# A change to a kernel

A Trainium2 kernel in raw Bass. Each change is traced through the code before it is run; then its result is given, and at the end why.

## The inputs

From the reference program:

~~~python
kernel_name = 'mk_hybrid_d1_jaxref_r8_27f811'
~~~

The reference program's inputs, by name, type and shape:

~~~text
L0_attn_a_x: float32 [8, 256, 128]
L0_attn_a_w_in_g: float32 [384, 128]
L0_attn_a_b_in_g: float32 [384]
L0_attn_a_w_out_g: float32 [128, 128]
L0_attn_a_b_out_g: float32 [128]
L0_attn_a_w_in_l: float32 [384, 128]
L0_attn_a_b_in_l: float32 [384]
L0_attn_a_w_out_l: float32 [128, 128]
L0_attn_a_b_out_l: float32 [128]
L0_attn_a_w_f: float32 [128, 256]
L0_attn_a_b_f: float32 [128]
L0_attn_b_w_qkv: float32 [128, 512]
L0_attn_b_b_qkv: float32 [512]
L0_attn_b_w_g: float32 [128, 256]
L0_attn_b_b_g: float32 [256]
L0_attn_b_w_p: float32 [256, 128]
L0_attn_b_b_p: float32 [128]
L0_ffn_cn_w1: float32 [128, 128]
L0_ffn_cn_b1: float32 [128]
L0_ffn_cn_w2: float32 [128, 64]
L0_ffn_cn_b2: float32 [64]
L0_ffn_cn_w3: float32 [64, 32]
L0_ffn_cn_b3: float32 [32]
L0_ffn_cn_w4: float32 [32, 1]
L0_ffn_cn_b4: float32 [1]
L0_ffn_gc_w1: float32 [128, 64]
L0_ffn_gc_b1: float32 [64]
L0_ffn_gc_w2: float32 [64, 32]
L0_ffn_gc_b2: float32 [32]
L0_ffn_gc_w3: float32 [32, 1]
L0_ffn_gc_b3: float32 [1]
L0_ffn_adaptive_range: float32 [1]
~~~

## The kernel

This version passes the check below. Parts that the changes do not touch are left out, as marked.

~~~python
from contextlib import ExitStack
import concourse.bass as bass
from concourse import mybir
F32 = mybir.dt.float32
F32R = mybir.dt.float32r
ALU = mybir.AluOpType
ACT = mybir.ActivationFunctionType
AX_X = mybir.AxisListType.X
P = 128
BATCH, SEQ, E = 8, 256, 128
TOK = BATCH * SEQ
TILES = TOK // P
UT = 512
# ... lines 14 to 16 left out
AH, AD = 16, 8
AG, AJ = 4, 4
WIN = 16
# ... lines 20 to 23 left out
    at, out = 0, {}
    for name, width in spec:
# ... lines 26 to 28 left out
W_ATT, W_ATT_N = columns([
    ("in_l", 3 * E), ("in_g", 3 * E), ("b_in_l", 2), ("b_in_g", 2),
    ("out_g", E), ("out_l", E), ("f_g", E), ("f_l", E), ("b_v_g", P), ("b_v_l", P), ("b_out_g", P), ("b_out_l", P), ("b_f", E)])
W_REST, W_REST_N = columns([
# ... lines 33 to 37 left out
CONST, CONST_N = columns([
    ("ident", P), ("cos_q", SEQ), ("sin_q", SEQ), ("cos_k", SEQ), ("sin_k", SEQ),
    ("heads", 2 * E), ("causal", P), ("mean", 32), ("spread", 4 * P), ("centre", P), ("sign", 1)])
class Chain:
    def __init__(self, eng, sem):
        self.eng, self.sem, self.n = eng, sem, 0
    def after(self, ins):
        self.n += 1
        ins.then_inc(self.sem, 1)
        self.eng.wait_ge(self.sem, self.n)
def layernorm_buffers(nc, ctx):
    sb = lambda name, shape: ctx.enter_context(nc.sbuf_tensor(f"ln_{name}", shape, F32))
    return {"xn": sb("xn", [P, TILES, E]), "xt": sb("xt", [P, TOK]), "stats": sb("stats", [P, TILES, 6]),
            "mv": sb("mv", [P, TILES, 2]), "std": sb("std", [P, TILES]), "rstd": sb("rstd", [P, TILES]),
            "shift": sb("shift", [P, TILES]),
            "eps": sb("eps", [P, 1])}
class LayerNorm:
    def __init__(self, nc, ctx, mem, tag):
        def sem(name):
            return ctx.enter_context(nc.semaphore(f"{tag}_{name}"))
        self.nc, self.x_res, self.bank = nc, mem["x_res"], None
        self.ident = mem["const"][:, CONST["ident"][0]:CONST["ident"][0] + P]
        ln = mem["ln"]
        self.xn, self.xt, self.stats, self.mv = ln["xn"], ln["xt"], ln["stats"], ln["mv"]
        self.std, self.rstd, self.shift, self.eps = ln["std"], ln["rstd"], ln["shift"], ln["eps"]
# ... lines 63 to 90 left out
    def normalise_on_vector(self, dve, chain, u):
# ... lines 92 to 95 left out
        for i in range(TPU * u, TPU * (u + 1)):
            nc.vector.tensor_scalar(self.xn[:, i, :], self.x_res[:, i, :], self.mv[:, i, 0:1],
                                    self.rstd[:, i:i + 1], ALU.subtract, ALU.mult).then_inc(self.xn_ready, 1)
# ... lines 99 to 108 left out
    def copy(self, act, u):
        act.wait_ge(self.turned, u + 1)
        self.nc.scalar.copy(self.xt[:, UT * u:UT * (u + 1)], self.bank(u)[:, :]).then_inc(self.xt_ready, 1)
KINDS = "lg"
A_UNITS = 2 * UNITS
BATCHES = TOK // SEQ
HALVES = 2 * BATCHES
HT = UT // 2
EARLY = ("proj",)
def unit_of(v):
    return 2 * (v // 4) + v % 2
def kind_of(v):
# ... lines 121 to 127 stand in the diff
    for p in range(1, UNITS):
        add(p - 1, 0, ("normalise", p), ("xt", p))
# ... lines 130 to 135 stand in the diff
        add(v + 1, 1, ("evac", v))
    for b in range(BATCHES):
        add(2 * b + 2, 1, ("o_store", b))
        add(2 * b + 2, 3, ("o_load", b))
        add(2 * b + 3, 2, ("r_store", b))
# ... lines 141 to 149 stand in the diff
            ev.append(("load", v + 3))
# ... lines 151 to 157 stand in the diff
            extra = more.pop((v, c), [])
# ... lines 159 to 164 stand in the diff
    tail = [ev_ for key in sorted(more) for ev_ in more[key]]
    last = UNITS - 1
    early = [("next_stats", p) for p in range(last)] + [("next_norm", p) for p in range(last)]
    early += [("next_xt", p) for p in range(last)]
    at = tail.index(("evac", HALVES - 1)) + 1
    ev += tail[:at] + early + tail[at:] + [("next_stats", last), ("next_norm", last), ("next_xt", last)]
    return ev, chunks, banks
def attention_stage(nc, mem, dram, x_in, ln, ln_next):
    events, chunks, banks = attention_events()
    first_chunk = [sum(chunks[:v]) for v in range(HALVES + 1)]
    first_bank = [sum(banks[:v]) for v in range(HALVES + 1)]
    keys = []
    for e in events:
        if e[0] == "weights":
            keys += [("w", "g"), ("w", "l"), ("bias",)]
        elif e[0] in ("xt", "proj", "max", "shift", "fuse", "next_xt"):
            keys.append(e)
    use = {key: n for n, key in enumerate(keys)}
    mine = [key for key in keys if key[0] not in ("xt", "next_xt")]
    filled = {key: n + 1 for n, key in enumerate(mine)}
    with ExitStack() as ctx:
        def sb(name, shape, dt=F32):
            return ctx.enter_context(nc.sbuf_tensor(name, shape, dt))
        def ps(name, shape):
            return ctx.enter_context(nc.psum_tensor(name, shape, F32))
        def sem(name):
            return ctx.enter_context(nc.semaphore(name))
        x_res, wa, const = mem["x_res"], mem["w_att"], mem["const"]
        qbd = [sb(f"a_qbd{i}", [P, AG, AJ, UT], F32R) for i in range(2)]
        kst = [sb(f"a_kst{i}", [P, AG, UT], F32R) for i in range(2)]
        vx = [sb(f"a_vx{i}", [P, TPU, AH, 32]) for i in range(4)]
# ... lines 196 to 202 stand in the diff
        o_val = sb("a_o_val", [P, UT])
# ... lines 204 to 210 stand in the diff
        work = [ps(f"a_work{i}", [P, 512]) for i in range(3)]
        pv_bank = [ps(f"a_pv{i}", [P, 512]) for i in range(2)]
        ln.bank = lambda u: work[use[("xt", u)] % 3]
        ln_next.bank = lambda u: work[use[("next_xt", u)] % 3]
        xt = ln.xt
        x_loaded = [sem(f"x_loaded{p}") for p in range(UNITS)]
        ident_loaded, w_loaded, w_out_loaded, aux_set = (
            sem(n) for n in ("ident_loaded", "w_loaded", "w_out_loaded", "aux_set"))
        eps_set = sem("eps_set")
        zeroed = sem("zeroed")
        zeroed_too = sem("zeroed_too")
        w_ready = sem("w_ready")
        bias_ready = sem("bias_ready")
# ... lines 224 to 229 stand in the diff
        v_ready = sem("v_ready")
        ml_ready = sem("ml_ready")
        mrow_ready = sem("mrow_ready")
        mrow_placed = sem("mrow_placed")
# ... lines 234 to 244 left out
        col = lambda name: slice(W_ATT[name][0], sum(W_ATT[name]))
        def in_bank(eng, key):
            eng.wait_ge(work_mm, filled[key])
            return work[use[key] % 3]
        def read(key):
            kind = key[0]
            if kind == "proj":
                _, u, part = key
                return {"k": (lo_ready, 2 * u + 1), "q": (lo_ready, 2 * u + 2), "v": (v_ready, u + 1)}[part]
            if kind == "w":
                return w_ready, 1 + "gl".index(key[1])
            if kind == "bias":
                return bias_ready, 1
# ... lines 258 to 267 stand in the diff
            load_x = lambda p: sp.dma_start(x_res[:, TPU * p:TPU * (p + 1), :], x_tiles[:, TPU * p:TPU * (p + 1), :]
                                            ).then_inc(x_loaded[p], 16)
            load_x(0)
            sp.dma_start(const[:, 0:P], dram["const"][:, 0:P]).then_inc(ident_loaded, 16)
            first = W_ATT["out_g"][0]
            sp.dma_start(wa[:, 0:first], dram["w_att"][:, 0:first]).then_inc(w_loaded, 16)
            for p in range(1, UNITS):
                load_x(p)
            for kind in range(2):
                for which in range(2):
                    dst = dram["parts"][kind][which].rearrange("(h r) t -> h r t", r=32)[:, 24:32, :]
                    src = dram["aux"][kind, which]
                    sp.dma_start(dst, bass.AP(src.tensor, src.offset, [[0, AH], [UT, 8], [1, UT]])
                                 ).then_inc(aux_set, 16)
            for e in events:
                if e[0] == "proj" and e[2] != "v":
                    _, u, k = e
                    n = "kq".index(k)
                    if u >= 2 and n == 0:
                        for b in range(2):
                            sp.wait_ge(qk_loaded[2 * b + u % 2], 80 * (u // 2))
                    sp.wait_ge(hi_ready, 2 * u + n + 1)
                    sp.wait_ge(lo_ready, 2 * u + n + 1)
# ... lines 291 to 295 left out
                elif e[0] == "load":
# ... lines 297 to 299 left out
                    sp.wait_ge(parts_stored, 96 * (u + 1))
                    if v < 4:
                        sp.wait_ge(aux_set, 64)
                        sp.wait_ge(zeroed, 2 if u else 1)
                        sp.wait_ge(zeroed_too, 1)
                    else:
                        sp.wait_ge(st_ready, 2 * first_chunk[v - 3])
                    sp.dma_start(kst[u % 2][:, :, cols].bitcast(F32),
                                 dram["parts"][u % 2][0].rearrange("(g p) t -> p g t", p=P)[:, :, cols]
                                 ).then_inc(qk_loaded[v % 4], 16)
                    queries = dram["parts"][u % 2][1].rearrange("(g j r) t -> j r g t", g=AG, j=AJ)
                    for j in range(AJ):
                        sp.dma_start(qbd[u % 2][32 * j:32 * j + 32, :, j, cols].bitcast(F32),
# ... lines 313 to 324 stand in the diff
                elif e[0] == "o_store":
                    b = e[1]
                    sp.wait_ge(o_evacuated, 2 * b + 2)
                    if b >= 1:
                        sp.wait_ge(val_loaded, 32 * b)
                        sp.wait_ge(den_loaded, 32 * b)
                    sp.dma_start(dram["o"].rearrange("a p t -> p a t"), o_raw[:, :, :]).then_inc(o_stored, 16)
                elif e[0] == "o_load":
                    b = e[1]
                    sp.wait_ge(o_stored, 16 * (b + 1))
                    if b >= 1:
                        sp.wait_ge(o_scaled, b)
                    o, part = dram["o"].tensor, UT // 8
                    for dst, at, rows in ((den[0:96, :], 24 * UT, [[32 * UT, AJ], [UT, 3], [1, UT]]),
                                          (den[96:P, :], (P + 27) * UT, [[32 * UT, AJ], [part, 8], [1, part]])):
                        sp.dma_start(dst, bass.AP(o, at, rows)).then_inc(den_loaded, 16)
                    for dst, at, n in ((o_val[0:96, :], 0, 24), (o_val[96:P, :], P * UT, 8)):
                        sp.dma_start(dst, bass.AP(o, at, [[32 * UT, AJ], [UT, n], [1, UT]])).then_inc(val_loaded, 16)
                elif e[0] == "r_store":
                    b = e[1]
                    sp.wait_ge(rec_ready, b + 1)
                    if b >= 1:
                        sp.wait_ge(rec_loaded, 16 * b)
                    sp.dma_start(dram["r"], rec[:, :]).then_inc(r_stored, 16)
                elif e[0] == "r_load":
                    b = e[1]
                    sp.wait_ge(r_stored, 16 * (b + 1))
                    sp.dma_start(o_rec[:, :], bass.AP(dram["r"].tensor, 0, [[UT, AH], [0, 8], [1, UT]])
                                 ).then_inc(rec_loaded, 16)
# ... lines 354 to 359 stand in the diff
                nc.gpsimd.memset(vx[i][:, :, :, :], 0.0).then_inc(pool_chain, 1)
                pool.wait_ge(pool_chain, 1 + i)
                for g in range(AG):
                    last = nc.gpsimd.memset(vx[i][:, :, 4 * g:4 * g + 4, 24 + g], 1.0)
                last.then_inc(zeroed, 1)
            for e in events:
                if e[0] == "biases":
                    pool.wait_ge(bias_ready, 1)
                    pool.wait_ge(ln.xn_ready, TILES)
# ... lines 369 to 381 stand in the diff
            chain = Chain(dve, dve_chain)
            nc.vector.memset(qbd[0][:, 0:2, :, :].bitcast(F32), 0.0).then_inc(zeroed_too, 1)
            for p in range(UNITS):
                dve.wait_ge(x_loaded[p], 16)
# ... lines 386 to 391 stand in the diff
                elif e[0] == "next_stats":
                    dve.wait_ge(x_done, 2 * e[1] + 2)
                    ln_next.statistics(chain, e[1])
                elif e[0] == "next_norm":
                    ln_next.normalise_on_vector(dve, chain, e[1])
                elif e[0] == "proj" and e[2] != "v":
                    _, u, k = e
                    bank = in_bank(dve, e)
                    dve.wait_ge(hi_ready, 2 * u + "kq".index(k) + 1)
                    if u >= 1:
                        dve.wait_ge(parts_stored, 96 * u)
                    at = W_ATT["b_in_" + kind_of(u)][0] + (1 if k == "k" else 0)
                    nc.vector.scalar_tensor_tensor(
                        out=lo[k][:, :], in0=bank[:, :], scalar=wa[:, at:at + 1],
                        in1=hi[k][:, :].bitcast(F32), op0=ALU.add, op1=ALU.subtract).then_inc(lo_ready, 1)
                elif e[0] == "weights":
                    bank = in_bank(dve, ("bias",))
                    dve.wait_ge(w_out_loaded, 16)
                    nc.vector.tensor_tensor(bias[:, :], bank[:, 0:E], wa[:, col("b_f")], ALU.add).then_inc(bias_ready, 1)
# ... lines 411 to 429 stand in the diff
                    dve.wait_ge(den_loaded, 32 * (b + 1))
                    if b >= 1:
                        dve.wait_ge(r_stored, 16 * b)
                    nc.vector.reciprocal(rec[:, :], den[:, :]).then_inc(rec_ready, 1)
                elif e[0] == "fuse":
# ... lines 435 to 438 left out
                    nc.vector.tensor_tensor(xs, bank[:, 0:SEQ], xs, ALU.add).then_inc(x_done, 1)
        @block.scalar
        def _(act):
# ... lines 442 to 444 left out
            for e in events:
                if e[0] == "xt":
# ... lines 447 to 451 left out
                elif e[0] == "proj" and e[2] != "v":
                    _, u, k = e
                    bank = in_bank(act, e)
                    if u == 0:
                        act.wait_ge(w_loaded, 16)
                    else:
# ... lines 458 to 463 stand in the diff
                    u = e[1]
                    bank = in_bank(act, e)
                    act.wait_ge(zeroed, 3 + u % 4)
                    if u >= 4:
                        act.wait_ge(pv_done, first_chunk[4 * (u // 2 - 2) + 2 + u % 2 + 1])
                    for g in range(AG):
                        off = 8 * (g % 3)
                        ins = nc.scalar.copy(
                            vx[u % 4][:, :, 4 * g:4 * g + 4, off:off + 8],
                            bank[:, :].rearrange("p (t g j d) -> p t g j d", t=TPU, g=AG, j=AJ)[:, :, g, :, :])
# ... lines 474 to 478 left out
                elif e[0] == "shift":
# ... lines 480 to 483 left out
                    nc.scalar.copy(mrow[:, :], bank[0:32, 0:HT]).then_inc(mrow_ready, 1)
# ... lines 485 to 493 left out
                elif e[0] == "evac":
                    v = e[1]
                    at = HT * (v % 2)
# ... lines 497 to 499 left out
                    nc.scalar.copy(o_raw[:, :, at:at + HT], pv_bank[v % 2][:, :].rearrange("p (a t) -> p a t", a=2)
                                   ).then_inc(o_evacuated, 1)
        @block.tensor
        def _(pe):
            def fill(key):
                n = use[key]
# ... lines 506 to 511 stand in the diff
                if c == 0 and half == 0:
                    pe.wait_ge(mrow_placed, 64 * (v + 1))
                if m >= 3:
                    pe.wait_ge(probs_ready, m - 2)
                q, k, out = qbd[u % 2], kst[u % 2], st[m % 3]
                if kind_of(v) == "g":
                    g, kt = c // 2, c % 2
                    at = HT * b + P * kt
                    pairs = q[:, g, 2 * half:2 * half + 2, HT * b:HT * (b + 1)]
# ... lines 521 to 553 left out
            pe.wait_ge(ident_loaded, 16)
            for e in events:
# ... lines 556 to 561 left out
                elif e[0] == "proj":
                    _, u, part = e
# ... lines 564 to 566 left out
                    first = UT * (u // 2)
# ... lines 568 to 574 left out
                    ins.then_inc(work_mm, 1)
                elif e[0] == "weights":
                    pe.wait_ge(w_out_loaded, 16)
                    for k in "gl":
                        bank = fill(("w", k))
                        pe.matmul(bank[:, 0:E], wa[:, col("out_" + k)], wa[:, col("f_" + k)], start=True, stop=True
                                  ).then_inc(work_mm, 1)
                    bank = fill(("bias",))
                    pe.wait_ge(w_ready, 2)
                    for n, k in enumerate("gl"):
                        pe.matmul(bank[:, 0:E], wa[:, col("b_out_" + k)], wa[:, col("f_" + k)],
                                  start=(n == 0), stop=False)
                        ins = pe.matmul(bank[:, 0:E], wa[:, col("b_v_" + k)], w_out[k][:, :],
                                        start=False, stop=(n == 1))
                    ins.then_inc(work_mm, 1)
                elif e[0] == "max":
# ... lines 591 to 606 stand in the diff
                    bank = fill(e)
                    pe.wait_ge(ml_ready, v + 1)
                    for t in range(2):
                        src = ml[:, AJ * t:AJ * (t + 1), :, :].rearrange("p j r g -> p (j r g)").bitcast(F32)
                        ins = pe.transpose(bank[0:32, P * t:P * (t + 1)], src, ln.ident)
                    ins.then_inc(work_mm, 1)
# ... lines 613 to 616 left out
                elif e[0] == "fuse":
                    b = e[1]
                    bank = fill(e)
                    pe.wait_ge(o_scaled, b + 1)
# ... lines 621 to 627 stand in the diff
HANDED = (2, 3)
def coupled_events(retention_follows):
    def slot(i, n, k, m):
        c, d = 2 * k, 2 * k + 1
        ev = [("tanh", c, m), ("tanh", d, m), ("l2", i, n), ("zc", k, m), ("c", c, m), ("c", d, m), ("zcopy", k, m)]
        ev += [("q", c), ("q", d)] if m == 0 else []
        ev += [("g2", i, n), ("l3", i, n), ("acc", c, m), ("acc", d, m), ("g3", i, n), ("g1", c, m + 1)]
        ev += [("z", i, n) if n < CYCLES - 1 else ("zc", i, n), ("g1", d, m + 1)]
        return ev
    ev = [("a", 0), ("a", 1), ("g1", 0, 0), ("g1", 1, 0), ("ctx",), ("l2", 0, 0), ("a", 2), ("glob", 0), ("g2", 0, 0),
# ... lines 638 to 647 left out
def coupled_stage(nc, mem, tag, out, ln, ln_next):
    events = coupled_events(ln_next is not None)
# ... lines 650 to 653 left out
    with ExitStack() as ctx:
        def sb(name, shape):
            return ctx.enter_context(nc.sbuf_tensor(f"{tag}_{name}", shape, F32))
        def ps(name, shape):
            return ctx.enter_context(nc.psum_tensor(f"{tag}_{name}", shape, F32))
        def sem(name):
            return ctx.enter_context(nc.semaphore(f"{tag}_{name}"))
        x_res, w, const = mem["x_res"], mem["w_rest"], mem["const"]
# ... lines 662 to 709 left out
        def _(sp):
# ... lines 711 to 713 left out
            if out is not None:
                for u in range(UNITS):
                    sp.wait_ge(x_done, u + 1)
# ... lines 717 to 719 left out
                sp.wait_ge(stored, 16 * UNITS)
            sp.wait_ge(xp_loaded, 32)
        @block.vector
        def _(dve):
            chain = Chain(dve, dve_chain)
            TT, TS = nc.vector.tensor_tensor, nc.vector.tensor_scalar
            dve.wait_ge(mem["rest_loaded"], 32)
# ... lines 727 to 729 left out
            TS(c1m[:, :], wcol("c1"), sign, -1.0, ALU.mult, ALU.mult).then_inc(small_ready, 1)
            for e in events:
# ... lines 732 to 739 left out
                elif e == ("c", 0, 0):
                    dve.wait_ge(small_ready, 1)
                    dve.wait_ge(glob_act, 3)
                    TS(k0[:, :], tg[:, :], k7[:, 0:1], 0.1, ALU.mult, ALU.add).then_inc(k0_ready, 1)
                    dve.wait_ge(k0_ready, 1)
                if e[0] == "c":
# ... lines 746 to 753 left out
                    TT(u_sb[n][t][:, :], c_sb[t][:, :], moved, ALU.mult).then_inc(u_ready, 1)
# ... lines 755 to 767 left out
                elif e[0] == "poly":
# ... lines 769 to 784 left out
                    TT(s[:, 5, :], s[:, 1, :], s[:, 0, :], ALU.add).then_inc(ab_ready, 1)
# ... lines 786 to 795 left out
                elif e[0] == "add":
# ... lines 797 to 800 left out
                    TT(x_res[:, tiles, :], x_res[:, tiles, :], axn[:, tiles, :], ALU.add).then_inc(x_done, 1)
# ... lines 802 to 807 left out
        def _(act):
            act.wait_ge(mem["rest_loaded"], 32)
# ... lines 810 to 863 left out
        def _(pe):
            pe.wait_ge(mem["rest_loaded"], 32)
            for e in events:
# ... lines 867 to 899 left out
                elif e[0] == "z":
                    _, i, n = e
                    pe.wait_ge(g3_ready, done[("g3", i, n)])
                    for t in (2 * i, 2 * i + 1):
                        own = slice(32 * t, 32 * t + 32)
# ... lines 905 to 907 left out
                elif e[0] == "zc":
# ... lines 909 to 912 left out
                    for k in range(TPU):
                        for t in (2 * i, 2 * i + 1):
                            own = slice(32 * t, 32 * t + 32)
# ... lines 916 to 918 left out
                elif e[0] == "acc":
# ... lines 920 to 923 left out
                    pe.matmul(pa[t][:, :], (c1s, c1m)[n][:, :], u_sb[n][t][:, :], start=False, stop=True,
                              skip_group_check=True).then_inc(acc_mm, 1)
# ... lines 926 to 930 left out
HG = 2
# ... lines 932 to 934 left out
def retention_events():
# ... lines 936 to 938 left out
    ev = [("in", "w_v"), ("in", "b_v")]
# ... lines 940 to 942 left out
    for u in range(UNITS + 1):
        after = {}
        if u > 0:
            after = {0: [("var", u - 1)], 1: [("rec", u - 1)] + [("next_norm", u - 2)] * (u > 1),
# ... lines 947 to 963 left out
def retention_stage(nc, mem, ln, ln_next):
    with ExitStack() as ctx:
        def sb(name, shape):
            return ctx.enter_context(nc.sbuf_tensor(f"r_{name}", shape, F32))
        def ps(name, shape):
            return ctx.enter_context(nc.psum_tensor(f"r_{name}", shape, F32))
        def sem(name):
            return ctx.enter_context(nc.semaphore(f"r_{name}"))
        x_res, w, const = mem["x_res"], mem["w_rest"], mem["const"]
# ... lines 973 to 979 left out
        qbd = sb("qbd", [P, 2, TOK])
# ... lines 981 to 993 left out
        events = retention_events()
        start = events.index(("biases",))
        first = [e[1:] if e[0] == "in" else e for e in events[:start] if e[0] in ("in", "xt")]
# ... lines 997 to 1000 left out
        later = []
# ... lines 1002 to 1010 left out
        before, last_in = {}, {}
        for key in keys:
# ... lines 1013 to 1015 left out
        filled = {key: n + 1 for n, key in enumerate(mine)}
        ln.bank = lambda u: wide[place[("xt", u)]]
        ln_next.bank = lambda u: wide[place[("next_xt", u)]]
        centred = sem("centred")
        work_mm = sem("work_mm")
# ... lines 1021 to 1041 left out
        def in_bank(eng, key):
            eng.wait_ge(work_mm, filled[key])
# ... lines 1044 to 1057 left out
        def _(pool):
            for e in events:
                if e[0] == "rot":
# ... lines 1061 to 1063 left out
                    nc.gpsimd.tensor_tensor(rot[k][:, UT * u:UT * (u + 1)], turned[n][0][:, :], turned[n][1][:, :],
                                            ALU.add).then_inc(rot_ready, 1)
# ... lines 1066 to 1070 left out
                elif e[0] == "evac":
# ... lines 1072 to 1075 left out
                    if u > 0:
                        pool.wait_ge(work_mm, filled[("proj", u - 1)])
                    nc.gpsimd.tensor_tensor(gated[hg][:, :], o_sb[hg][:, :], gate[:, hg, UT * u:UT * (u + 1)],
                                            ALU.mult).then_inc(swish_ready, 1)
        @block.vector
        def _(dve):
            chain = Chain(dve, dve_chain)
# ... lines 1083 to 1085 left out
            for h in range(2):
                nc.vector.tensor_reduce(parity[:, h:h + 1], by_head[:, h, :, 0], AX_X, ALU.add).then_inc(parity_ready, 1)
            for e in events:
# ... lines 1089 to 1091 left out
                elif e[0] == "in" and e[1][0] in "qk":
# ... lines 1093 to 1098 left out
                    nc.vector.scalar_tensor_tensor(
                        out=turned[n][i][:, :].rearrange("p (b t) -> p b t", b=2),
                        in0=bank[:, :].rearrange("p (b t) -> p b t", b=2), scalar=wcol("b" + key),
                        in1=again(ccol(("cos_", "sin_")[i] + k), 2), op0=ALU.add, op1=ALU.mult).then_inc(part_ready, 1)
                elif e[0] == "in" and e[1][0] == "v":
# ... lines 1104 to 1107 left out
                    nc.vector.tensor_tensor(val[:, i:i + 2, :], bank[:, :].rearrange("p (t v) -> p t v", t=2),
                                            again(b_v[:, :], 2), ALU.add).then_inc(val_ready, 1)
                elif e[0] == "u":
# ... lines 1111 to 1114 left out
                    nc.vector.tensor_tensor(kv[u % 2][:, :, :], bank[:, :].rearrange("p (t v) -> p t v", t=2),
                                            again(ccol("heads"), 2), ALU.mult).then_inc(kv_ready, 1)
                elif e[0] == "s":
# ... lines 1118 to 1122 left out
                    nc.vector.tensor_tensor(masked[n % 3][:, :, :, :, :].rearrange("p a t h i -> p (a t h) i"),
                                            s_bank[n % 2][:, :, :, :, :].rearrange("p a t h i -> p (a t h) i"),
                                            again(ccol("causal"), 8), ALU.mult).then_inc(masked_ready, 1)
                elif e[0] == "rec":
                    u = e[1]
                    dve.wait_ge(std_ready, u + 1)
                    if u > 0:
                        dve.wait_ge(work_mm, filled[("spread", u - 1, HG - 1)])
# ... lines 1131 to 1139 left out
                elif e[0] == "proj":
# ... lines 1141 to 1144 left out
                    nc.vector.tensor_tensor(xs, bank[:, :], xs, ALU.add).then_inc(x_done, 1)
# ... lines 1146 to 1150 left out
        def _(act):
# ... lines 1152 to 1156 left out
            for e in events:
# ... lines 1158 to 1173 left out
                elif e[0] == "kt":
                    bank = in_bank(act, e)
                    if e[1] >= 2:
                        act.wait_ge(work_mm, filled[("u", e[1] - 2)])
                    nc.scalar.copy(ktok[e[1] % 2][:, :, :].rearrange("p a b -> p (a b)"), bank[:, 0:2 * P]
                                   ).then_inc(ktok_ready, 1)
                elif e[0] == "evac":
# ... lines 1181 to 1183 left out
                    if u > 0:
                        act.wait_ge(swish_ready, n - 1)
                        act.wait_ge(work_mm, filled[("var", u - 1)])
                    nc.scalar.activation(sq[hg][:, :], o_bank[hg][:, :], ACT.Square).then_inc(sq_ready, 1)
                    nc.scalar.copy(o_sb[hg][:, :], o_bank[hg][:, :]).then_inc(o_ready, 1)
                elif e[0] == "var":
# ... lines 1190 to 1193 left out
                    nc.scalar.activation(std[:, :], bank[:, 0:SEQ], ACT.Sqrt, bias=ln.eps[:, 0:1]).then_inc(std_ready, 1)
# ... lines 1195 to 1199 left out
        def _(pe):
# ... lines 1201 to 1204 left out
            for e in events:
                if e[0] == "in" and e[1] in ("w_v", "b_v"):
# ... lines 1207 to 1211 left out
                    ins.then_inc(work_mm, 1)
# ... lines 1213 to 1240 left out
                elif e[0] == "s":
# ... lines 1242 to 1252 left out
                    for t in range(2):
                        at = UT * u + P * (2 * pair + t)
                        for a in range(2):
                            rows = slice(64 * hg + 32 * a, 64 * hg + 32 * a + 32)
# ... lines 1257 to 1297 left out
                elif e[0] == "spread":
                    u = e[1]
                    banks = [fill(e + (hg,)) for hg in range(HG)]
                    pe.wait_ge(rec_ready, u + 1)
                    for b in range(2):
                        for hg in range(HG):
                            own = slice(64 * hg, 64 * hg + 64)
# ... lines 1305 to 1321 left out
def build(nc, ins, out):
    parts = nc.dram_tensor("scratch_parts", (2, 2, AH * 32, UT), F32, kind="Internal").ap()
    dram = dict(ins)
    dram["parts"] = [[parts[kind, which] for which in range(2)] for kind in range(2)]
    dram["o"] = nc.dram_tensor("scratch_o", (2, P, UT), F32, kind="Internal").ap()
    dram["r"] = nc.dram_tensor("scratch_r", (P, AH * UT // P), F32, kind="Internal").ap()
    with ExitStack() as ctx:
        mem = {
            "x_res": ctx.enter_context(nc.sbuf_tensor("x_res", [P, TILES, E], F32)),
            "w_att": ctx.enter_context(nc.sbuf_tensor("w_att", [P, W_ATT_N], F32)),
            "w_rest": ctx.enter_context(nc.sbuf_tensor("w_rest", [P, W_REST_N], F32)),
            "const": ctx.enter_context(nc.sbuf_tensor("const", [P, CONST_N], F32)),
            "rest_loaded": ctx.enter_context(nc.semaphore("rest_loaded")),
        }
        mem["ln"] = layernorm_buffers(nc, ctx)
        ln = [LayerNorm(nc, ctx, mem, f"ln{i}") for i in range(4)]
# ... lines 1338 to 1341 left out
def _constants():
# ... lines 1343 to 1366 left out
    const = np.zeros((P, CONST_N), np.float32)
    def put(name, a):
        at, n = CONST[name]
# ... lines 1370 to 1388 left out
        at, n = spec[name]
# ... lines 1390 to 1392 left out
def kernel(**inputs):
# ... lines 1394 to 1400 left out
    spread = lambda v: np.broadcast_to(v[None, :], (P, v.shape[0]))
    order = np.arange(E).reshape(AG, AJ, AD)
    rows = np.concatenate([order[:3].transpose(1, 0, 2).reshape(-1), order[3].reshape(-1)])
# ... lines 1404 to 1421 left out
    rest = _pack(W_REST, W_REST_N, {
# ... lines 1423 to 1431 left out
    aux, const = _constants()
    nc = _bacc.Bacc("TRN2", target_bir_lowering=False, num_devices=1)
    arrays = {"x": a["a_x"].reshape(TOK, E), "w_att": att, "w_rest": rest, "aux": aux, "const": const}
    ins = {n: nc.dram_tensor("in_" + n, v.shape, F32, kind="ExternalInput").ap() for n, v in arrays.items()}
# ... lines 1436 to 1439 left out
~~~

## The check

Each version is built for the chip and then run in the instruction-level simulator with its race detector on. The run must end, and the outputs must be finite and agree with the reference within bounds. A version can fail by a data race, a semaphore race, a deadlock, NaN or inf, wrong values, a read of memory that it has not written, or a refusal by the build. The simulator fills memory that was never written with NaN and refuses most reads of bytes that still belong to an earlier tile.

## Change 1, to the kernel above

~~~diff
--- before.py
+++ after.py
@@ -121,7 +121,7 @@
     return KINDS[v % 2]
 def attention_events():
     chunks = [8 if kind_of(v) == "g" else 4 for v in range(HALVES)]
-    banks = [16 if kind_of(v) == "g" else 8 for v in range(HALVES)]
+    banks = [16 if kind_of(v) == "g" else 2 for v in range(HALVES)]
     maxima = lambda v: [("max", v, n) for n in range(banks[v])]
     more = {}
     add = lambda v, c, *ev: more.setdefault((v, c), []).extend(ev)
@@ -130,6 +130,9 @@
         for n, part in enumerate("kqv"):
             add(4 * (p - 1), 1 + n, ("proj", 2 * p, part))
             add(4 * (p - 1) + 1, 3 + n, ("proj", 2 * p + 1, part))
+    for v in range(4, HALVES, 2):
+        add(v - 3, 0, ("diagonal", v))
+    add(12, 2, ("rest",))
     add(1, 4, ("weights",))
     add(3, 2, ("biases",))
     for v in range(HALVES):
@@ -141,9 +144,9 @@
         add(2 * b + 3, 4, ("r_load", b))
         add(2 * b + 3, 6, ("scale", b))
         add(2 * b + 4, 2, ("fuse", b))
-    ev = [("xt", 0)] + [("proj", 0, part) for part in "kqv"] + [("load", 0)]
-    ev += [("proj", 1, part) for part in "kqv"] + [("load", 1), ("load", 2)]
-    ev += maxima(0) + [("minus", 0), ("shift", 0)] + maxima(1) + [("minus", 1), ("shift", 1)]
+    ev = [("xt", 0)] + [("proj", 0, part) for part in "kq"] + [("diagonal", 0), ("proj", 0, "v"), ("load", 0)]
+    ev += [("proj", 1, part) for part in "kq"] + maxima(0) + [("minus", 0), ("proj", 1, "v"), ("shift", 0), ("diagonal", 2)]
+    ev += [("load", 1), ("load", 2)]
     for v in range(HALVES):
         spread = maxima(v + 2) if v + 2 < HALVES else []
         if v + 3 < HALVES:
@@ -151,7 +154,9 @@
         ev += [("st", v, 0, 0), ("st", v, 0, 1)]
         for c in range(chunks[v]):
             ev += [("exp", v, c, 0), ("exp", v, c, 1)]
-            ahead = spread[c * len(spread) // chunks[v]:(c + 1) * len(spread) // chunks[v]]
+            ahead = spread[2 * c:2 * c + 2]
+            if v == 0:
+                ahead = ahead + maxima(1)[(0, 2, 7, 12)[c]:(2, 7, 12, 16)[c]]
             if c + 1 < chunks[v]:
                 ahead = ahead[:1] + [("st", v, c + 1, 0)] + ahead[1:] + [("st", v, c + 1, 1)]
             ev += ahead
@@ -159,6 +164,8 @@
             ev += [e for e in extra if e[0] in EARLY]
             ev.append(("pv", v, c))
             ev += [e for e in extra if e[0] not in EARLY]
+        if v == 0:
+            ev += [("minus", 1), ("shift", 1)]
         if spread:
             ev.append(("minus", v + 2))
             more.setdefault((v + 1, 0), []).insert(0, ("shift", v + 2))
@@ -196,7 +203,12 @@
         probs = [sb(f"a_probs{i}", [P, 1024]) for i in range(4)]
         hi = {k: sb(f"a_{k}hi", [P, UT], F32R) for k in "kq"}
         lo = {k: sb(f"a_{k}lo", [P, UT], F32R) for k in "kq"}
-        mx = sb("a_mx", [P, 2 * AJ, AG])
+        later = lambda name, first, n: mem[name][:, first:first + n]
+        kbd = later("w_rest", 0, AH // 2 * HT).rearrange("p (h t) -> p h t", h=AH // 2)
+        q_of = [later("const", P + UT * i, UT).rearrange("p (n w t) -> p n w t", w=2, t=WIN) for i in range(2)]
+        k_all = later("const", P + 2 * UT, UT)
+        in_head, own_head = sb("a_in_head", [P, AH]), sb("a_own_head", [P, AH // 2])
+        mx, mx_l = sb("a_mx", [P, 2 * AJ, AG]), sb("a_mx_l", [P, 2, AH])
         ml = sb("a_ml", [P, 2 * AJ, 2, AG], F32R)
         mrow = sb("a_mrow", [32, HT], F32R)
         o_raw = sb("a_o_raw", [P, 2, UT])
@@ -204,7 +216,7 @@
         den = sb("a_den", [P, AH * UT // P])
         rec = sb("a_rec", [P, AH * UT // P])
         o_rec = sb("a_o_rec", [P, UT])
-        o_nrm = [sb(f"a_o_nrm{i}", [P, UT]) for i in range(2)]
+        o_nrm = sb("a_o_nrm", [P, UT])
         w_out = {k: sb(f"a_w_out_{k}", [P, E]) for k in KINDS}
         bias = sb("a_bias", [P, E])
         st = [ps(f"a_st{i}", [P, 512]) for i in range(3)]
@@ -224,6 +236,10 @@
         bias_added = sem("bias_added")
         work_mm = sem("work_mm")
         max_done = sem("max_done")
+        own_ready = sem("own_ready")
+        q_zeroed = sem("q_zeroed")
+        k_copied, q_copied = sem("k_copied"), sem("q_copied")
+        diagonal_first, diagonal_later = sem("diagonal_first"), sem("diagonal_later")
         hi_ready, lo_ready = sem("hi_ready"), sem("lo_ready")
         parts_stored = sem("parts_stored")
         qk_loaded = [sem(f"qk_loaded{i}") for i in range(4)]
@@ -258,10 +274,10 @@
             if kind == "max":
                 return max_done, first_bank[key[1]] + key[2] + 1
             return {"xt": ln.xt_ready, "next_xt": ln_next.xt_ready, "shift": mrow_ready, "fuse": x_done}[kind], key[1] + 1
-        def max_step(v, n):
-            if kind_of(v) == "g":
-                return n // 8, n % 8 // 2, 2 * (n % 2), 2
-            return n // AG, n % AG, 0, 4
+        def max_step(n):
+            return n // 8, n % 8 // 2, 2 * (n % 2)
+        def diagonal_ready(v):
+            return (diagonal_first, 1) if v == 0 else (diagonal_later, v // 2)
         @block.sync
         def _(sp):
             x_tiles = x_in.rearrange("(i p) e -> p i e", p=P)
@@ -313,12 +329,15 @@
                                      queries[j][:, :, cols]).then_inc(qk_loaded[v % 4], 16)
                     if v == 2:
                         sp.dma_start(wa[:, first:], dram["w_att"][:, first:]).then_inc(w_out_loaded, 16)
-                        sp.dma_start(const[:, P:], dram["const"][:, P:]).then_inc(mem["rest_loaded"], 16)
-                        sp.dma_start(mem["w_rest"][:, :], dram["w_rest"]).then_inc(mem["rest_loaded"], 16)
+                elif e[0] == "rest":
+                    sp.wait_ge(work_mm, filled[("max", HALVES - 2, 1)])
+                    sp.dma_start(const[:, P:], dram["const"][:, P:]).then_inc(mem["rest_loaded"], 16)
+                    sp.dma_start(mem["w_rest"][:, :], dram["w_rest"]).then_inc(mem["rest_loaded"], 16)
                 elif e[0] == "shift":
                     v = e[1]
                     cols = slice(HT * (v // 2 % 2), HT * (v // 2 % 2 + 1))
                     sp.wait_ge(mrow_ready, v + 1)
+                    sp.wait_ge(qk_loaded[v % 4], 80 * (v // 4 + 1))
                     for j in range(AJ):
                         sp.dma_start(qbd[v % 2][32 * j + 24:32 * j + 26, :, j, cols].bitcast(F32),
                                      mrow[8 * j:8 * j + 8, :].bitcast(F32)).then_inc(mrow_placed, 16)
@@ -354,6 +373,8 @@
         @block.gpsimd
         def _(pool):
             nc.gpsimd.memset(ln.eps[:, :], EPS).then_inc(eps_set, 1)
+            for i in range(2):
+                nc.gpsimd.memset(q_of[i][:, :, 1 - i, :], 0.0).then_inc(q_zeroed, 1)
             nc.gpsimd.memset(qbd[0][:, 2:4, :, :].bitcast(F32), 0.0).then_inc(zeroed, 1)
             nc.gpsimd.memset(qbd[1][:, :, :, :].bitcast(F32), 0.0).then_inc(zeroed, 1)
             for i in range(4):
@@ -369,13 +390,22 @@
                     for i in range(TILES):
                         ins = nc.gpsimd.tensor_tensor(x_res[:, i, :], x_res[:, i, :], bias[:, :], ALU.add)
                     ins.then_inc(bias_added, 1)
+                elif e[0] == "diagonal" and e[1] > 0:
+                    v = e[1]
+                    pool.wait_ge(k_copied, v // 4 + 1)
+                    pool.wait_ge(own_ready, 1)
+                    pool.wait_ge(work_mm, filled[("max", v - 2, 1)])
+                    at = HT * (v // 2 % 2)
+                    for h in range(AH // 2):
+                        ins = nc.gpsimd.tensor_scalar(kbd[:, h, :], k_all[:, at:at + HT], own_head[:, h:h + 1], None, ALU.mult)
+                    ins.then_inc(diagonal_later, 1)
                 elif e[0] == "scale":
                     b = e[1]
                     pool.wait_ge(val_loaded, 32 * (b + 1))
                     pool.wait_ge(rec_loaded, 16 * (b + 1))
-                    if b >= 2:
-                        pool.wait_ge(work_mm, filled[("fuse", b - 2)])
-                    nc.gpsimd.tensor_tensor(o_nrm[b % 2][:, :], o_val[:, :], o_rec[:, :], ALU.mult
+                    if b >= 1:
+                        pool.wait_ge(work_mm, filled[("fuse", b - 1)])
+                    nc.gpsimd.tensor_tensor(o_nrm[:, :], o_val[:, :], o_rec[:, :], ALU.mult
                                             ).then_inc(o_scaled, 1)
         @block.vector
         def _(dve):
@@ -386,6 +416,9 @@
                 ln.statistics(chain, p)
                 if p == 1:
                     ln.normalise_on_vector(dve, chain, 0)
+            dve.wait_ge(ident_loaded, 16)
+            chain.after(nc.vector.tensor_reduce(in_head[:, :], ln.ident.rearrange("p (h d) -> p h d", d=AD), AX_X, ALU.add))
+            nc.vector.tensor_tensor(own_head[:, :], in_head[:, 0:AH // 2], in_head[:, AH // 2:AH], ALU.add).then_inc(own_ready, 1)
             for e in events:
                 if e[0] == "normalise":
                     ln.normalise_on_vector(dve, chain, e[1])
@@ -411,19 +444,37 @@
                 elif e[0] == "max":
                     _, v, n = e
                     bank = in_bank(dve, e)
-                    qt, g, j, heads = max_step(v, n)
-                    nc.vector.tensor_reduce(mx[:, AJ * qt + j:AJ * qt + j + heads, g],
-                                            bank[:, :].rearrange("p (h k) -> p h k", h=heads), AX_X, ALU.max
-                                            ).then_inc(max_done, 1)
+                    if kind_of(v) == "g":
+                        qt, g, j = max_step(n)
+                        nc.vector.tensor_reduce(mx[:, AJ * qt + j:AJ * qt + j + 2, g],
+                                                bank[:, :].rearrange("p (h k) -> p h k", h=2), AX_X, ALU.max
+                                                ).then_inc(max_done, 1)
+                    else:
+                        nc.vector.tensor_reduce(mx_l[:, :, AH // 2 * n:AH // 2 * (n + 1)],
+                                                bank[:, 0:HT].rearrange("p (t h k) -> p t h k", t=2, k=WIN), AX_X, ALU.max
+                                                ).then_inc(max_done, 1)
+                elif e == ("diagonal", 0):
+                    dve.wait_ge(k_copied, 1)
+                    dve.wait_ge(own_ready, 1)
+                    for h in range(AH // 2):
+                        ins = nc.vector.tensor_scalar(kbd[:, h, :], k_all[:, 0:HT], own_head[:, h:h + 1], None, ALU.mult)
+                    ins.then_inc(diagonal_first, 1)
                 elif e[0] == "minus":
                     v = e[1]
                     dve.wait_ge(max_done, first_bank[v + 1])
                     if v >= 1:
                         dve.wait_ge(mrow_ready, v)
-                    chain.after(nc.vector.tensor_scalar(ml[:, :, 0, :], mx[:, :, :], -1.0, None, ALU.mult))
-                    nc.vector.scalar_tensor_tensor(out=ml[:, :, 1, :], in0=mx[:, :, :], scalar=-1.0,
-                                                   in1=ml[:, :, 0, :].bitcast(F32), op0=ALU.mult,
-                                                   op1=ALU.subtract).then_inc(ml_ready, 1)
+                    for t in range(2):
+                        most = mx[:, AJ * t:AJ * (t + 1), :]
+                        if kind_of(v) == "l":
+                            most = mx_l[:, t, :].rearrange("p (g j) -> p j g", g=AG)
+                        first, second = (ml[:, AJ * t:AJ * (t + 1), i, :] for i in range(2))
+                        chain.after(nc.vector.tensor_scalar(first, most, -1.0, None, ALU.mult))
+                        ins = nc.vector.scalar_tensor_tensor(out=second, in0=most, scalar=-1.0, in1=first.bitcast(F32),
+                                                             op0=ALU.mult, op1=ALU.subtract)
+                        if t == 0:
+                            chain.after(ins)
+                    ins.then_inc(ml_ready, 1)
                     dve.wait_ge(ml_ready, v + 1)
                 elif e[0] == "r_store":
                     b = e[1]
@@ -458,6 +509,17 @@
                         act.wait_ge(parts_stored, 96 * u)
                         act.wait_ge(lo_ready, 2 * u)
                     at = W_ATT["b_in_" + kind_of(u)][0] + (1 if k == "k" else 0)
+                    if kind_of(u) == "l" and k == "k":
+                        if u > 0:
+                            act.wait_ge(*diagonal_ready(2 * u - 2))
+                        nc.scalar.activation(k_all[:, :], bank[:, :], ACT.Identity, bias=wa[:, at:at + 1]).then_inc(k_copied, 1)
+                    elif kind_of(u) == "l":
+                        if u > 0:
+                            act.wait_ge(work_mm, filled[("max", 2 * u - 2, 1)])
+                        act.wait_ge(q_zeroed, 2)
+                        for i in range(2):
+                            nc.scalar.activation(q_of[i][:, :, i, :], bank[:, :].rearrange("p (n w t) -> p n w t", w=2, t=WIN)[:, :, i, :],
+                                                 ACT.Identity, bias=wa[:, at:at + 1]).then_inc(q_copied, 1)
                     nc.scalar.activation(hi[k][:, :], bank[:, :], ACT.Identity, bias=wa[:, at:at + 1]
                                          ).then_inc(hi_ready, 1)
                 elif e[0] == "proj":
@@ -506,6 +568,19 @@
                 if n >= 3:
                     pe.wait_ge(*read(keys[n - 3]))
                 return work[n % 3]
+            def window_maxima(bank, u, b, n):
+                pe.wait_ge(*diagonal_ready(2 * u + 2 * b))
+                pe.wait_ge(q_copied, u + 2)
+                rows = slice(64 * n, 64 * n + 64)
+                for t in range(2):
+                    for i in range(2):
+                        for j in range(4):
+                            pair = (HT * b + P * t) // (2 * WIN) + j
+                            first = P * t + 2 * WIN * j + WIN * i
+                            out = bank[32 * j:32 * j + 32, P * t:P * (t + 1)].rearrange("p (h k) -> p h k", h=AH // 2)
+                            ins = pe.matmul(out, q_of[i][rows, pair, :, :].rearrange("p w t -> p (w t)"), kbd[rows, :, first:first + WIN],
+                                            start=(i == 0), stop=(i == 1), skip_group_check=True)
+                return ins
             def scores(v, c, half):
                 u, b = unit_of(v), v // 2 % 2
                 m = 2 * (first_chunk[v] + c) + half
@@ -591,16 +666,17 @@
                     _, v, n = e
                     u, b = unit_of(v), v // 2 % 2
                     bank = fill(e)
-                    if n == 0:
-                        pe.wait_ge(qk_loaded[v % 4], 80 * (v // 4 + 1))
-                    q, k = qbd[u % 2], kst[u % 2]
-                    qt, g, j, heads = max_step(v, n)
-                    at = HT * b + P * qt
-                    own = slice(HT * b, HT * (b + 1)) if kind_of(u) == "g" else slice(at, at + P)
-                    width = 512 // heads
-                    for i in range(heads):
-                        ins = pe.matmul(bank[:, width * i:width * (i + 1)], q[:, g, j + i, at:at + P], k[:, g, own],
-                                        start=True, stop=True)
+                    if kind_of(u) == "l":
+                        ins = window_maxima(bank, u, b, n)
+                    else:
+                        if n == 0:
+                            pe.wait_ge(qk_loaded[v % 4], 80 * (v // 4 + 1))
+                        q, k = qbd[u % 2], kst[u % 2]
+                        qt, g, j = max_step(n)
+                        at = HT * b + P * qt
+                        for i in range(2):
+                            ins = pe.matmul(bank[:, HT * i:HT * (i + 1)], q[:, g, j + i, at:at + P], k[:, g, HT * b:HT * (b + 1)],
+                                            start=True, stop=True)
                     ins.then_inc(work_mm, 1)
                 elif e[0] == "shift":
                     v = e[1]
@@ -621,7 +697,7 @@
                     for t in range(2):
                         for i, k in enumerate(KINDS):
                             at = HT * i + P * t
-                            ins = pe.matmul(bank[:, P * t:P * (t + 1)], o_nrm[b % 2][:, at:at + P],
+                            ins = pe.matmul(bank[:, P * t:P * (t + 1)], o_nrm[:, at:at + P],
                                             w_out[k][:, :], start=(i == 0), stop=(i == 1))
                     ins.then_inc(work_mm, 1)
 CYCLES, PAIRS = 3, UNITS // 2
~~~

### Trace

1. The diff, hunk by hunk.
 - `banks`: a local half drops from 8 to 2 maximum steps, so `first_bank` changes.
 - New events `("diagonal", v)` and `("rest",)`.
 - The prologue is reordered: `maxima(0)` stays there, and `maxima(1)` leaves it.
 - `ahead` takes `spread[2*c:2*c+2]` and, at v = 0, parts of `maxima(1)`. `minus 1` and `shift 1` follow v = 0.
 - Buffers: `kbd` in `w_rest`, `q_of` and `k_all` in `const`, new `in_head`, `own_head`, `mx_l`; one `o_nrm` instead of two.
 - New semaphores `own_ready`, `q_zeroed`, `k_copied`, `q_copied`, `diagonal_first`, `diagonal_later`.
 - `max_step` loses its local case; `diagonal_ready` is new.
 - Sync: the rest load moves behind the last local maximum, and the shift gains a wait on `qk_loaded`.
 - Pool: memsets of `q_of`, the `diagonal` build for v > 0, and a changed `scale` wait.
 - Vector: `own_head`, a local reduce, `diagonal 0`, and `minus` in two parts.
 - Scalar: copies into `k_all` and `q_of`.
 - PE: `window_maxima`, the new `max` branch, and `fuse` on one `o_nrm`.

2. Constants. TOK = 2048 and UT = 512; the loops give UNITS = 4, A_UNITS = 8, BATCHES = 8, HALVES = 16. `KINDS = "lg"` makes even v local. So `banks` = 2, 16, 2, 16, ... and `first_bank` = 0, 2, 18, 20, 36, ...

3. Scratch space. `const` columns P to P + 3*512 end at 1664. CONST_N is 128 + 1024 + 256 + 128 + 32 + 512 + 128 + 1 = 2209, so they fit. `kbd` takes 8 * 256 = 2048 columns of `w_rest`; the spec of W_REST is left out, so that width is not checked. New tiles are tiny, and one `o_nrm` (2 KiB per partition) is removed.

4. Does the late rest load overwrite live scratch? It waits `filled[("max", HALVES - 2, 1)]`, the last local maximum, v = 14. The PE's reads of `kbd` and `q_of` end there, and that matmul itself waited `diagonal_later` 7, so Pool's reads of `k_all` are over too. Closed.

5. Diagonal handshakes. For v = 2 Pool needs `k_copied` 1 and max(0,1); for v = 4, `k_copied` 2 and max(2,1); for v = 14, `k_copied` 4 and max(12,1). `diagonal_ready` gives later 1, 2, 7 for those, matching Pool's order. The rewrite of `k_all` for u = 2 waits `diagonal_ready(2)`, which is later 1. `q_copied` rises by 2 per local unit, so u + 2 = 2, 4, 6, 8 is exact.

6. Can the second window group lose partial sums? For each t, `start=(i == 0)` runs over the four quadrants and then i = 1 accumulates. The Trainium skill's PSUM page says a `first_mm` clears bits over the bank in the written quadrants. Clearing at t = 1 hits t = 0's columns only after their sums are finished, and data is kept. The operands agree: 64 rows, 32 columns of `q_of`, moving 8 x 16, output 32 x 128. This is sound.

7. Bank reads by the scalar copies. `k_all` and the two `q_of` copies precede the `hi` copy on ScalarE, which the PSUM page gives as a strict FIFO queue. Vector's `lo` waits `hi_ready`, and the PE refills behind `lo_ready`. No collision is visible here.

8. Prologue keys in order: xt 0; proj 0 k, q, v; proj 1 k, q; max(0,0); max(0,1); proj 1 v; shift 0. `diagonal 0` precedes max(0) on Vector and waits for `k_copied` 1 and `own_ready` 1, both raised by earlier work. Shift 0 on Sync waits for `qk_loaded[0]` = 80 from `load 0`, queued earlier on Sync. The prologue can finish, leaving `max_done` at 2.

9. Now v = 0, c = 0. `chunks[0]` is 4 and `spread` = `maxima(2)` has two entries, so `spread[0:2]` is both. `maxima(1)[0:2]` is appended, giving max(2,0), max(2,1), max(1,0), max(1,1). Then `ahead[:1] + [("st", ...)] + ahead[1:] + [("st", ...)]` puts score events between them. `st` is not a key, and the extras of chunk 0 come after `ev += ahead`. So these four are consecutive entries of `keys`.

10. Do the consumer counts still match that order? `read` returns `max_done, first_bank[key[1]] + key[2] + 1`. This assumes that all maxima of v = 1 precede those of v = 2. For max(2,0) it returns 18 + 0 + 1 = 19. The actual increment of max(2,0) is the third.

11. Following `fill`, whose body is `if n >= 3: pe.wait_ge(*read(keys[n - 3]))`:
 - max(2,0): three back is max(0,1), value 2, met.
 - max(2,1): three back is proj 1 v, `v_ready` 2, met.
 - max(1,0): three back is shift 0, `mrow_ready` 1, met.
 - max(1,1): three back is max(2,0), so the PE waits `max_done >= 19`.

12. Can `max_done` reach 19 there? Only Vector's `max` branches increment it, once each. Before max(1,1) the sequence holds max(0,0), max(0,1), max(2,0), max(2,1), max(1,0): five increments. Vector's next maximum is max(1,1), whose `in_bank` waits for `work_mm` at a value that this blocked PE matmul must raise. The PE queue is in order, so no later maximum is issued. The count stays at 5.

13. Could an earlier race come first? Waits up to that point use prologue counts in true order, and `in_bank` uses `filled`, built from the real event order. A too-small wait would appear later: max(1,0)'s reader is given as 3 although it is really fifth, and `minus 1` waits only 18 of 20. Both lie at or beyond the PE's stop: the first is used by the key after max(1,1), and the second follows the whole of v = 0. They are not reached.

14. Remaining places, briefly. `scale` waits `filled[("fuse", b - 1)]` before reusing the single `o_nrm`; fuse b - 1 is at slot 2b + 2 and scale b at 2b + 3, so that wait is satisfiable. In `minus`, the first three of the four Vector writes are chained and the last raises `ml_ready`, which is waited for.

15. Weighing. The stop at max(1,1) depends on no timing: a wait for 19 against a maximum of 5 holds on every schedule. The miscounts that would race come after it. The forecast is a deadlock between PE and Vector during v = 0, chunk 0, caused by maxima counted in v order but issued with v = 2 ahead of v = 1.

Verdict before the run: it deadlocks (chance of passing: 3 in 100).

### Result

The version deadlocked.

~~~text
DeadlockException: Deadlock detected!
simulate(): machine quiescent with 25 timeline(s) still parked — deadlock:
  core 0 I-128: parked on SemWait { wait: SyncWait { sync_type: semaphore, id: 147, ant_name: Some("hi_ready"), wait_mode: sem_ge_imm, wait_value: Some(5), wait_reg: None }, receive_overhead_ns: 0 }
  core 0 I-1409: parked on SemWait { wait: SyncWait { sync_type: semaphore, id: 105, ant_name: Some("ln0_turned"), wait_mode: sem_ge_imm, wait_value: Some(2), wait_reg: None }, receive_overhead_ns: 8 }
  core 0 I-2320: parked on SemWait { wait: SyncWait { sync_type: semaphore, id: 140, ant_name: Some("max_done"), wait_mode: sem_ge_imm, wait_value: Some(19), wait_reg: None }, receive_overhead_ns: 29 }
  core 0 I-534: parked on SemWait { wait: SyncWait { sync_type: semaphore, id: 143, ant_name: Some("k_copied"), wait_mode: sem_ge_imm, wait_value: Some(2), wait_reg: None }, receive_overhead_ns: 8 }
  core 0 I-745: parked on SemWait { wait: SyncWait { sync_type: semaphore, id: 139, ant_name: Some("work_mm"), wait_mode: sem_ge_imm, wait_value: Some(13), wait_reg: None }, receive_overhead_ns: 7 }
[cut]
~~~

## Trying a fix

Steps 10 to 12 found it: I-2320's parked wait, `max_done` 19, is `read`'s value for max(2,0). The message is cut after five lines. A repair must number maxima by `events`, preserving the new order; `minus` needs it too, since 18 undercounts for v = 1.

~~~diff
--- before.py
+++ after.py
@@ -181,4 +181,5 @@
     first_chunk = [sum(chunks[:v]) for v in range(HALVES + 1)]
     first_bank = [sum(banks[:v]) for v in range(HALVES + 1)]
+    max_count = {key: n + 1 for n, key in enumerate([e for e in events if e[0] == "max"])}
     keys = []
     for e in events:
@@ -273,5 +274,5 @@
                 return bias_ready, 1
             if kind == "max":
-                return max_done, first_bank[key[1]] + key[2] + 1
+                return max_done, max_count[key]
             return {"xt": ln.xt_ready, "next_xt": ln_next.xt_ready, "shift": mrow_ready, "fuse": x_done}[kind], key[1] + 1
         def max_step(n):
@@ -462,5 +463,5 @@
                 elif e[0] == "minus":
                     v = e[1]
-                    dve.wait_ge(max_done, first_bank[v + 1])
+                    dve.wait_ge(max_done, max_count[("max", v, banks[v] - 1)])
                     if v >= 1:
                         dve.wait_ge(mrow_ready, v)
~~~

Each maximum now gets its position in `events`, the order in which Vector increments `max_done`: max(2,0) gives 3, max(1,0) gives 5, `minus 1` waits for 20 and `minus 2` for 4. From v = 3 on the counts equal the old ones. No space or semaphore is added. The risk is a later fault in the window maxima, the scratch reuse or a left-out line, none of which has run yet; the printed handshakes look closed. Chance of passing: 82 in 100.

The patched version passed the check.

The pass bears out that the wait for 19 was the stop. The too-small counts for v = 1 stood behind it, and the same patch mends them; the check found no other fault in the patched version, and the patched version was not run on a chip. The patch cures the fault and gives up nothing of the change. The `minus` hunk was not tested alone. "None of which has run yet" is false of the window maxima, of the first rebuild of `kbd` and of some left-out lines, such as those of `proj` on the PE: max(2,0) and max(2,1) came before the stop. The rewrites of `k_all` and `q_of` for u = 2 and the late rest load had not run.

## Why change 1 failed

The rule that decides is in the code: a wait's value must be no lower than the number of increments up to and including the one it waits for, unless something else orders that one, and it must be reachable without any work that stands behind the wait. Before the change, maxima were issued in order of v, so the prefix sums in `first_bank` gave that number.

A chip would hang too (not run): the Trainium skill's page on debugging hangs names unsatisfiable semaphore waits as a cause of hangs.

The trace in hindsight. The verdict was right. Steps 9 to 12 decided it.

Step 13 is false in "the first is used by the key after max(1,1)": the key after it is xt 1, whose three-back is max(2,1). The low value 3 for max(1,0) is used by the second key after max(1,1), which is max(1,2). This does not alter the finding.

The too-small `minus 1` wait was rightly placed behind the stop; the patched version replaces it through `max_count`.

Step 3 left the width of `w_rest` open on left-out lines. The patched version's pass settles that.

To carry over. When a change reorders or interleaves the events of units that share one counting semaphore, recompute each wait's value from the new issue order, since prefix sums over unit numbers hold only while units are issued in that order.
